# A change to a kernel

A Trainium2 kernel in raw Bass. Each change is traced through the code before it is run; then its result is given, and at the end why.

## The inputs

From the reference program:

~~~python
kernel_name = 'mk_adj_resnorm_d2_adj_r2_55b89d'
~~~

The reference program's inputs, by name, type and shape:

~~~text
x: float32 [8, 1024, 384]
adj: float32 [8, 1024, 1024]
L0_gnn_wq: float32 [384, 384]
L0_gnn_bq: float32 [384]
L0_gnn_wk: float32 [384, 384]
L0_gnn_bk: float32 [384]
L0_gnn_wv: float32 [384, 384]
L0_gnn_bv: float32 [384]
L0_gnn_wo: float32 [384, 384]
L0_gnn_bo: float32 [384]
L0_gnn_w1: float32 [384, 1536]
L0_gnn_b1: float32 [1536]
L0_gnn_w2: float32 [1536, 384]
L0_gnn_b2: float32 [384]
L0_gnn_alpha1: float32 [384]
L0_gnn_gamma1: float32 [384]
L0_gnn_alpha2: float32 [384]
L0_gnn_gamma2: float32 [384]
L1_gnn_Wq: float32 [384, 384]
L1_gnn_bq: float32 [384]
L1_gnn_Wk: float32 [384, 384]
L1_gnn_bk: float32 [384]
L1_gnn_Wv: float32 [384, 384]
L1_gnn_bv: float32 [384]
L1_gnn_beta: float32 []
~~~

## The kernel

This version passes the check below. Parts that the changes do not touch are left out, as marked.

~~~python
from contextlib import ExitStack
import concourse.bass as bass
from concourse import mybir
F32 = mybir.dt.float32
F32R = mybir.dt.float32r
ALU = mybir.AluOpType
ACT = mybir.ActivationFunctionType
P = 128
B, N, D = 8, 1024, 384
FF = 1536
QT = N // P
KT = D // P
CH = 512
NC = N // CH
TPC = CH // P
FT = FF // P
HEADS = (8, 12)
HD = (D // HEADS[0], D // HEADS[1])
GROUP = (2, 4)
VCOL = (64, 32)
RMS_EPS, LN_EPS = 1e-6, 1e-5
MASKED = -9e15
BIG = 3.0e38
STEPS = [QT * h for h in HEADS]
STEP0 = [0, STEPS[0]]
NSTEP = sum(STEPS)
GROUPS = [STEPS[l] // GROUP[l] for l in (0, 1)]
GROUP0 = [0, GROUPS[0]]
NGROUP = sum(GROUPS)
QK = 2 * KT
FIRST_UNITS = [("x", k, 0) for k in range(KT)] + [("qk", u, 0) for u in range(2)]
UNITS = (FIRST_UNITS + [("v", t, 0) for t in range(2)]
# ... lines 33 to 39 left out
PROJ = len(UNITS[0])
SPLIT = PROJ - QT
VLATE = PROJ - TPC
LATE = (4, 3)
PE_LATE = ({-3: (0, 1), -1: (2, 3)}, {-3: (1,), -2: (2, 3)})
DVE_LATE = ({-2: (0, 1), -1: (2,), 0: (3,)}, {-3: (1,), -2: (2, 3)})
NEXT = KT + 2
TR = 2 * NC * KT
HU = NC * FT
LAST = 4
HIDDEN_AHEAD = 3
YS = HU - LAST - 1
ROOTS = 4 * QT
AHEAD = 3
TS = AHEAD + 1
PTS = 8
AS = 2
ADJ_USES = QT // AS
NORM_STEPS = (6, 10, 14)
NORM_LAST = (7, 8, 9)
def done(l, kind, i, c):
    return UNITS[l].index((kind, i, c)) + 1
def splits_through(l, n):
    return sum(kind != "v" for kind, _, _ in UNITS[l % 2][0:n + 1])
def bank_of(l, n):
    if n >= VLATE - 2 * l:
        return (7, 4, 5, 6, 4, 7)[n - VLATE + 2] if l == 1 else (6, 4, 5, 7)[n - VLATE]
    return ((7, 4, 5, 6, 0, 1, 2, 3) if l == 1 else (2, 3, 0, 1, 4, 5, 6, 7))[n % 8]
def last_in_bank(l, n, bank):
    return max((m for m in range(n) if bank_of(l, m) == bank), default=None)
def head_tile(h):
    return h // (P // HD[1])
EXTRA = HEADS[0] - 2
TAIL = 64 - HD[0]
def pair_col(is_k, part, pair):
    return ((2 * is_k + part) * HEADS[0] // 2 + pair) * N
def stack_col(is_k, h):
    return (is_k * HEADS[1] + h) * N
STACK_ROWS = (((0, 0), (1, 32)), ((0, 0), (1, 64)))
SHIFTED_TO = (64, 32)
HELPED = (5, 12)
SHIFTS = {("qk", 3, 1): 0, ("qk", 4, 1): 1, ("qk", 5, 1): 2}
COPIES = ([(u, 1, (0, 1)) for u in range(QK)],
          [(u, 0, (part,)) for part in range(2) for u in range(4)]
          + [(u, 1, (part,)) for u in range(QK) for part in range(2)])
BIASES = 2 * 4 + 2 + 2
def halved(layer, m):
    return layer == 1 and m <= 1
def stack_dmas(layer, m, is_k):
    moves = []
    for c in range(NC if halved(layer, m) else 1):
        if layer == 0:
            for half in range(2):
                for part in range(2):
                    moves.append((64 * half + HD[0], TAIL, part, pair_col(is_k, part, HEADS[0] // 2 - 1),
                                  64 * half + TAIL * m, c))
        else:
            for j in range(P // HD[1]):
                for part, row in STACK_ROWS[is_k]:
                    moves.append((j * HD[1], HD[1], part, stack_col(is_k, m * (P // HD[1]) + j), row, c))
    a, b = HELPED
    return [move + (int((i + 1) * a // b > i * a // b and not (halved(layer, m) and move[-1] == 0)),)
            for i, move in enumerate(moves)]
def stack_sem(layer, m, is_k):
    if (layer, m) == (1, 1):
        return 3 + is_k
    return 2 if (layer, m, is_k) == (1, KT - 1, 1) else is_k
def staged(layer, m, s, queue):
    tiles = [(l, i) for l in range(layer + 1) for i in range(KT if l < layer else m + 1)]
    return 16 * sum(d[-1] == queue for l, i in tiles for w in range(2) if stack_sem(l, i, w) == s
                    for d in stack_dmas(l, i, w))
def gnn_kernel(nc, x, adj, wq0, bq0, wk0, bk0, wv0, bv0, wo, bo, w1, b1, w2, b2, al1, ga1, al2, ga2,
               wq1, bq1, wk1, bk1, wv1, bv1, beta, out):
    with ExitStack() as ctx:
        def sb(name, shape, dt=F32, at=ctx):
            return at.enter_context(nc.sbuf_tensor(name, shape, dt))
        def sem(name):
            return ctx.enter_context(nc.semaphore(name))
        def dram(name, shape):
            return nc.dram_tensor(name, shape, F32, kind="Internal").ap()
        d_qk = dram("split_qk", [2, KT, 2, P, 2 * KT * P])
        d_v = dram("split_v", [2, P, 2 * KT * D])
        d_o = dram("split_o", [P, 2 * KT * D])
        d_ff = dram("split_ff", [FT, P, 2 * 2 * KT * P])
        X = sb("X", [P, QT, D])
        O = sb("O", [P, QT, D])
        V = sb("V", [P, QT, D])
        bvb = sb("bvb", [P, 2, D])
        rowsc = sb("rowsc", [P, 6, D])
        bo_b, b2_b, al1_b, ga1_b, al2_b, ga2_b = (rowsc[:, i, :] for i in range(6))
        small = sb("small", [P, 4 * KT + FT + 4])
        bqk = small[:, 0:4 * KT].rearrange("p (l w m) -> p l w m", l=2, w=2)
# ... lines 132 to 136 left out
        OT = sb("OT", [P, 2, P])
        stat = sb("stat", [P, QT, 13])
        first = ExitStack()
        sb("below_R0", [P, 16 * N], at=first)
        R0 = sb("R0", [P, KT * D], at=first)
        sb("below_T0", [P, 4 * N - KT * D], at=first)
        T0 = sb("T0", [P, TS, N], at=first)
        first.close()
        arena = sb("arena", [P, 24 * N], F32R)
# ... lines 146 to 152 left out
        PT = sb("PT", [P, PTS, QT, P], at=attn)
        T = sb("T", [P, TS, N], at=attn)
        sb("below_wqk", [P, P + P], at=attn)
        maskt = sb("maskt", [P, N], at=attn)
        A = sb("A", [P, AS, N], at=attn)
        attn.close()
        ffn = ExitStack()
        hT = sb("hT", [P, LAST, 2, CH], F32R, ffn)
        xT1 = sb("xT1", [P, NC, 2, KT, CH], F32R, ffn)
        sb("below_wos", [P, 2 * KT * D], at=ffn)
        wos = sb("wos", [P, 2, KT, D], F32R, ffn)
        ffn.close()
        hs = V[:, 0:KT, :].rearrange("p k n -> p (k n)")[:, 0:2 * CH].rearrange("p (i n) -> p i n", i=2)
        sq = V[:, KT, :]
        ps = ctx.enter_context(nc.psum_tensor("ps", [P, 8, CH], F32))
        def f32(ap):
            return ap.bitcast(F32)
        raw = [r_.rearrange("p k n -> p (k n)") for r_ in (V[:, 0:KT, :], V[:, KT:2 * KT, :], O[:, 0:KT, :])]
        consts_in = sem("consts_in")
        bias_in = sem("bias_in")
        ident_zero = sem("ident_zero")
        consts_ready = sem("consts_ready")
        pconst_ready = sem("pconst_ready")
        raw_in = [sem(f"raw_in{i}") for i in range(3)]
        w_scaled = sem("w_scaled")
        w_hi = sem("w_hi")
        w_lo = sem("w_lo")
        split_out = sem("split_out")
        bvb_in = sem("bvb_in")
        later_in = sem("later_in")
        later_step = sem("later_step")
        later_out = sem("later_out")
        x_in = [sem(f"x_in{t}") for t in range(QT)]
        wqk_in = [sem(f"wqk_in{i}") for i in range(4)]
        wv_in = sem("wv_in")
        proj_ready = sem("proj_ready")
        proj_hi = sem("proj_hi")
        proj_done = sem("proj_done")
        stacked = [[sem(f"stacked_{w}_{e}") for w in ("q", "k", "last", "mid_q", "mid_k")] for e in ("sync", "gpsimd")]
        shifted = [sem("shifted_q"), sem("shifted_k")]
        adj_in = [sem(f"adj_in{i}") for i in range(AS)]
        mask_step = sem("mask_step")
        mask_ready = sem("mask_ready")
        scores_ready = sem("scores_ready")
        sum_ready = sem("sum_ready")
        exp_ready = sem("exp_ready")
        pt_ready = sem("pt_ready")
        pt_evacA = sem("pt_evacA")
        pt_evacB = [sem("pt_evacB_vector"), sem("pt_evacB_scalar")]
        pv_ready = sem("pv_ready")
        ot_evac = sem("ot_evac")
        ob_half = sem("ob_half")
        ob_ready = sem("ob_ready")
        recip_ready = sem("recip_ready")
        norm_done = sem("norm_done")
        wo_in = sem("wo_in")
        ff_in = [sem(f"ff_in{f}") for f in range(FT)]
        tr_ready = sem("tr_ready")
        tr_hi = sem("tr_hi")
        tr_lo = sem("tr_lo")
        ao_ready = sem("ao_ready")
        xbo_ready = sem("xbo_ready")
# ... lines 215 to 237 left out
        def rows(w):
            return w.rearrange("(k p) n -> p k n", p=P)
        PIECES = []
        for l, (wq_, wk_, wv_) in enumerate(((wq0, wk0, wv0), (wq1, wk1, wv1))):
            order = "cols" if l else "pairs"
            PIECES.append((rows(wq_), float(HD[l]) ** -0.5, [d_qk[l, m, 0] for m in range(KT)], order))
# ... lines 244 to 247 left out
        for i in range(FT // KT):
            fs = range(i * KT, (i + 1) * KT)
            PIECES.append((rows(w1)[:, :, i * D:(i + 1) * D], None, [d_ff[f][:, 0:half] for f in fs], "cols"))
            PIECES.append((rows(w2)[:, i * KT:(i + 1) * KT, :], None, [d_ff[f][:, half:2 * half] for f in fs], "tiles"))
        PW = 2 * KT * D
        EARLY = 3
        LATER = [6, *range(7, len(PIECES)), 3, 4, 5]
        IN_START = 2
        def split_at():
            return arena[:, 16 * N + KT * D:16 * N + KT * D + PW]
        def third_unit(i):
            return arena[:, 20 * N + i * 2 * KT * P:20 * N + (i + 1) * 2 * KT * P]
        def raw_at(i):
            return raw[i] if i < EARLY else R0[:]
        def split_view(i, part):
            s = split_at()
            kind = PIECES[i][3]
            if kind == "cols":
                return s.rearrange("p (m h k c) -> p h k m c", m=KT, h=2, k=KT)[:, part]
            if kind == "rows":
                return s.rearrange("p (h k n) -> p h k n", h=2, k=KT)[:, part]
            return s.rearrange("p (f h n) -> p h f n", f=KT, h=2)[:, part]
        def raw_view(i):
            v = raw_at(i)
            if PIECES[i][3] == "cols":
                return v.rearrange("p (k m c) -> p k m c", k=KT, m=KT)
            return v.rearrange("p (k n) -> p k n", k=KT)
        def split_parts(i, part):
# ... lines 276 to 281 left out
            for a in range(2):
                pair = heads[:, :, 0:EXTRA * HD[0]].rearrange("p k (m a c) -> p a k m c", a=2, c=HD[0])[:, a]
                tail = heads[:, :, (EXTRA + a) * HD[0]:(EXTRA + a + 1) * HD[0]].rearrange("p k (m c) -> p k m c", c=TAIL)
                for src, at in ((pair, slice(64 * a, 64 * a + HD[0])), (tail, slice(64 * a + HD[0], 64 * (a + 1)))):
                    out_.append((units[:, :, :, at], src[:, :, 0:2, :]))
                    out_.append((third[:, :, at], src[:, :, 2, :]))
            return out_
        def piece_outs(i):
            return len(PIECES[i][2])
        EARLY_OUT = 16 * sum(piece_outs(i) for i in range(EARLY))
        def later_out_through(k):
            return 16 * sum(piece_outs(i) for i in LATER[0:k + 1])
        def stack(is_k, h):
            c = stack_col(is_k, h)
            return arena[0:96, c:c + N]
        def half_rows(is_k, part, h):
            r, c = 64 * (h % 2), pair_col(is_k, part, h // 2)
            return arena[r:r + HD[0], c:c + N]
        def v_cols(layer, h):
            return slice(h * HD[layer], (h + 1) * HD[layer])
        def last_of_group(layer, s):
            return s < STEPS[layer] and s % GROUP[layer] == GROUP[layer] - 1
        def wait_alone(eng, sem_, value):
            eng.wait_ge(sem_, value)
            eng.sem_inc(waits_passed, 1)
        def unit_weights(sp, l, u):
            sp.dma_start(f32(wqk[:, u % 4, :]), d_qk[l, u // 2, u % 2]).then_inc(wqk_in[u % 4], 16)
        def first_weights(sp, l, units):
            for u in units:
                if u < 2:
                    unit_weights(sp, l, u)
            sp.dma_start(f32(wv[:]).rearrange("p h k n -> p (h k n)"), d_v[l]).then_inc(wv_in, 16)
            for u in units:
                if u >= 2:
                    unit_weights(sp, l, u)
        def store_and_next(sp, b, t):
            sp.wait_ge(x_free, b * QT + t + 1)
            nb = (b + 1) % B
            sp.dma_start(X[:, t, :], x[nb, t * P:(t + 1) * P, :]).then_inc(x_in[t], 16)
            sp.wait_ge(out_ready, b * QT + t + 1)
            sp.dma_start(out[b, t * P:(t + 1) * P, :], O[:, t, :]).then_inc(out_done[t], 16)
        def copy_stacks(eng, b, l, u, chunk, parts, mine):
            m, is_k = u // 2, u % 2
            cols = slice(chunk * CH, (chunk + 1) * CH) if halved(l, m) else slice(0, N)
            n = done(l, "qk", u, chunk)
            if l == 1 and m == KT - 1 and parts == (0,):
                for queue in range(2):
                    wait_alone(eng, stacked[queue][3 + is_k], b * staged(1, KT - 1, 3 + is_k, queue) + staged(1, 1, 3 + is_k, queue))
                wait_alone(eng, shifted[is_k], b * KT + 2)
            if parts == (0,):
                wait_alone(eng, proj_hi, b * 2 * SPLIT + l * SPLIT + splits_through(l, n - 1))
            else:
                wait_alone(eng, proj_done, b * 2 * PROJ + l * PROJ + n)
            for row, n, part, col, at, c, queue in stack_dmas(l, m, is_k):
                if queue == mine and part in parts and (c == chunk or not halved(l, m)):
                    eng.dma_start(f32(arena[at:at + n, col + cols.start:col + cols.stop]),
                                  f32(staging(l, u, part)[row:row + n, cols])
                                  ).then_inc(stacked[queue][stack_sem(l, m, is_k)], 16)
        def shift_unit(copy, u):
            is_k, at = u % 2, SHIFTED_TO[u % 2]
            for j in range(P // HD[1]):
                col = stack_col(is_k, u // 2 * (P // HD[1]) + j)
                mm = copy(arena[at:at + HD[1], col:col + N], f32(staging(1, u, 0)[j * HD[1]:(j + 1) * HD[1], :]))
            mm.then_inc(shifted[is_k], 1)
        def wait_stacks(eng, b, l, m, is_k):
            s_ = stack_sem(l, m, is_k)
            for s in (is_k, 2) if s_ == 2 else (s_,):
                for queue in range(2):
                    eng.wait_ge(stacked[queue][s], b * staged(1, KT - 1, s, queue) + staged(l, m, s, queue))
        def o_space(i):
            return O[:].rearrange("p t n -> p (t n)")[:, i * N:(i + 1) * N]
        def staging(l, u, part):
            if l != 1:
                return arena[:, pair_col(u % 2, part, u // 2):pair_col(u % 2, part, u // 2) + N]
            if u // 2 == 1:
                c = stack_col(u % 2, HEADS[1] - 2 + part)
                return arena[:, c:c + N]
            if u != QK - 1:
                return stg[:, u % 2, part, :]
            return o_space(2 * part).bitcast(F32R)
        def adj_rows(l, t):
            return o_space(1) if l == 1 and t == 0 else A[:, (t + 1 - l) % AS, :]
        def t_slot(l, s):
            if l == 0:
                return T0[:, s % TS, :]
            return PT[:, 2 + s, :, :].rearrange("p k q -> p (k q)") if s < 2 else T[:, s % TS, :]
        def pt_slot(i):
            return (i + PTS // 2) % PTS
        def acts_b(l, i):
            return i % 4 == 1 if l == 1 else i % 2 == 1
        def scores_at(l, i):
            ahead = ((3,), (3, 4), (), (3,))[i % 4] if l == 1 else (AHEAD,)
            return [i + a for a in ahead if i + a < STEPS[l]]
        def exps_at(l, i):
            ahead = ((2,), (2, 3), (), (2,))[i % 4] if l == 1 and i >= 0 else (2,)
            return [i + a for a in ahead if i + a < STEPS[l]]
        def products_at(l, i):
            g = (i - l) // GROUP[l] - 1
            return g if (i - l) % GROUP[l] == 0 and 0 <= g < GROUPS[l] else None
        def t_bank(i, part):
            return 4 + (2 * i + part) % 3
        def pt_half(l, i, part):
            dst, src = PT[:, pt_slot(i), :, :], ps[:, t_bank(i, part), :]
            if l == 0:
                return dst[:, :, part * 64:part * 64 + 64], src.rearrange("p (k q) -> p k q", k=QT)
            return dst[:, part * 4:part * 4 + 4, :], src.rearrange("p (k q) -> p k q", k=4)
        def evacs_b(l, i, by):
            return sum(acts_b(l, j) == by for j in range(i))
        def wait_evac_b(eng, b, l, i, by):
            count = sum(evacs_b(l_, STEPS[l_], by) for l_ in (0, 1))
            eng.wait_ge(pt_evacB[by], b * count + l * evacs_b(0, STEPS[0], by) + evacs_b(l, i, by))
        def copied_at(l, i):
            G = GROUP[l]
            return i // G - 1 if G < i < STEPS[l] + G and i % G == G - 1 else None
        def scaled_at(l, i):
            return copied_at(l, i - l)
        def rms(link, b, idx, t, gain):
            nc.vector.wait_ge(rms_ready, b * 2 * QT + idx + 1)
            link(nc.vector.scalar_tensor_tensor(out=O[:, t, :], in0=O[:, t, :], scalar=stat[:, t, 2:3], in1=gain,
                                                op0=ALU.mult, op1=ALU.mult))
        def row_stats(src, t):
            nc.vector.bn_stats(stat[:, t, 4:10], src).then_inc(stats_step, 1)
        def row_variance(b, idx, t):
            wait_alone(nc.vector, stats_step, b * 2 * QT + idx + 1)
            nc.vector.bn_aggr(stat[:, t, 10:12], stat[:, t, 4:10]).then_inc(var_ready, 1)
        def norms_at(i):
            tiles = [(t, NORM_LAST if t == QT - 1 else NORM_STEPS) for t in range(QT)]
            return [(t, part) for t, after in tiles for part in range(3) if i == (t + 1) * HEADS[1] - 1 + after[part]]
        def layer_norm(b, src, dst, idx, t):
            nc.vector.wait_ge(ln_ready, b * 2 * QT + idx + 1)
            return nc.vector.tensor_scalar(dst, src, stat[:, t, 10:11], stat[:, t, 12:13], ALU.subtract, ALU.mult)
        def inverse_root(pool, b, n, src, eps, dst):
            nc.gpsimd.tensor_tensor(src, src, eps, ALU.add).then_inc(root_step, 1)
            pool.wait_ge(root_step, b * ROOTS + n)
            return nc.gpsimd.tensor_tensor(dst, src, powc, ALU.pow)
        def lo_tr(dve, b, k):
            c, kt = k % (NC * KT) // KT, k % KT
            dve.wait_ge(tr_hi, b * TR + k + 1)
            dve.tensor_tensor(xT1[:, c, 1, kt, :], ps[:, tr_bank(k), :], f32(xT1[:, c, 0, kt, :]), ALU.subtract
                              ).then_inc(tr_lo, 1)
        def tail_sum(dve, b, t):
            dve.wait_ge(pre2_ready, b * QT + t + 1)
            dve.wait_ge(y_rows, b * QT + t + 1)
            dve.tensor_tensor(O[:, t, :], ps[:, t % TPC, 0:D], O[:, t, :], ALU.add).then_inc(res_ready, 1)
        def tail_norms(dve, b, link, t):
            rms(link, b, QT + t, t, al2_b)
            dve.wait_ge(pool_step, b * QT + t + 1)
            link(dve.tensor_tensor(O[:, t, :], O[:, t, :], X[:, t, :], ALU.add))
            row_stats(O[:, t, :], t)
            row_variance(b, t, t)
        def tail_end(dve, b, t):
            layer_norm(b, O[:, t, :], X[:, t, :], t, t).then_inc(x_ready, 1)
        def lo_unit(dve, b, l, n):
            kind, i, c = UNITS[l % 2][n]
            src, sl = ps[:, bank_of(l, n), :], slice(c * CH, (c + 1) * CH)
            if kind == "v":
                dve.wait_ge(proj_ready, b * 2 * PROJ + l * PROJ + n + 1)
                dve.tensor_tensor(V[:, i, :], src[:, 0:D], bvb[:, l, :], ALU.add).then_inc(proj_done, 1)
                return
            splits = splits_through(l, n)
            dve.wait_ge(proj_hi, b * 2 * SPLIT + l * SPLIT + splits)
            if kind == "x":
                dve.tensor_tensor(xT[:, 1, i, sl], src, f32(xT[:, 0, i, sl]), ALU.subtract).then_inc(proj_done, 1)
            else:
                m, is_k = i // 2, i % 2
                if (l, i, c) == (1, QK - 1, 0):
                    dve.wait_ge(mask_ready, b * QT + 1)
                dve.scalar_tensor_tensor(
                    out=staging(l, i, 1)[:, sl], in0=src, scalar=bqk[:, l % 2, is_k, m:m + 1],
                    in1=f32(staging(l, i, 0)[:, sl]), op0=ALU.add, op1=ALU.subtract).then_inc(proj_done, 1)
        def feed_forward(b, link):
            dve = nc.vector
# ... lines 454 to 456 left out
            def x1(t):
                rms(link, b, t, t, al1_b)
                dve.tensor_tensor(O[:, t, :], O[:, t, :], ga1_b, ALU.add).then_inc(x1_ready, 1)
# ... lines 460 to 493 left out
        def tr_bank(k):
            if k < NC * KT:
                return k
            return (7, 0, 1)[k % KT] if k < NC * KT + KT else 7
        def ao_bank(t):
            return (6 + t) % 8
        def transposed_unit(pe, k):
            c, kt = k % (NC * KT) // KT, k % KT
            for j in range(TPC):
                mm = pe.transpose(ps[:, tr_bank(k), j * P:(j + 1) * P], O[:, c * TPC + j, kt * P:(kt + 1) * P], ident[:])
            mm.then_inc(tr_ready, 1)
        block = ctx.enter_context(nc.Block())
        @block.sync
        def _(sp):
            for i in range(EARLY):
                sp.dma_start(raw[i].rearrange("p (k n) -> p k n", k=KT), PIECES[i][0]).then_inc(raw_in[i], 16)
            for t in range(QT):
                sp.dma_start(X[:, t, :], x[0, t * P:(t + 1) * P, :]).then_inc(x_in[t], 16)
            for i in range(EARLY):
                sp.wait_ge(w_lo, i + 1)
                if i == 2:
                    sp.dma_start(d_v[0], f32(wv[:]).rearrange("p h k n -> p (h k n)")).then_inc(split_out, 16)
                else:
                    for m in range(KT):
                        src = wqk[:, 2 * m + i, :] if m < 2 else third_unit(i)
                        sp.dma_start(d_qk[0, m, i], f32(src)).then_inc(split_out, 16)
            with nc.Fori(0, B, engines=[sp.engine], hint_back_edge=True) as b:
                for l in (0, 1):
                    if l == 1:
                        wait_alone(sp, later_out, later_out_through(len(LATER) - 1))
                        sp.wait_ge(ao_ready, b * QT + QT)
                        for u in range(4):
                            unit_weights(sp, l, u)
                        sp.dma_start(f32(wv[:]).rearrange("p h k n -> p (h k n)"), d_v[l]).then_inc(wv_in, 16)
                    for u, c, parts in COPIES[l]:
                        copy_stacks(sp, b, l, u, c, parts, 0)
                        if l == 1 and (u, c, parts) == (3, 0, (0,)):
                            sp.wait_ge(x_ready, b * QT + QT)
                            sp.dma_start(adj_rows(l, 0), adj[b, 0:P, :]).then_inc(adj_in[0], 16)
                        if u + 4 < QK and c == 1 and 1 in parts:
                            if l == 0:
                                wait_alone(sp, split_out, EARLY_OUT)
                            sp.wait_ge(proj_ready, b * 2 * PROJ + l * PROJ + done(l, "qk", u, 1))
                            unit_weights(sp, l, u + 4)
                        if u == 3 and c == NC - 1 and 1 in parts:
                            sp.dma_start(adj_rows(l, l), adj[b, l * P:(l + 1) * P, :]).then_inc(adj_in[l], 16)
                    for t in range(1 + l, QT):
                        if t >= AS:
                            sp.wait_ge(sum_ready, b * NSTEP + STEP0[l] + (t - AS + 1) * HEADS[l])
                        sp.dma_start(adj_rows(l, t), adj[b, t * P:(t + 1) * P, :]).then_inc(adj_in[t % AS], 16)
                        if l == 1 and t >= 3:
                            store_and_next(sp, b, t - 3)
                    if l == 0:
                        wait_alone(sp, later_out, later_out_through(0))
                        sp.wait_ge(sum_ready, b * NSTEP + STEPS[0])
                        sp.dma_start(f32(wos[:]).rearrange("p h k n -> p (h k n)"), d_o).then_inc(wo_in, 16)
                        wait_alone(sp, later_out, later_out_through(len(LATER) - 1))
                        sp.wait_ge(scores_ready, b * NSTEP + STEPS[0])
                        for f in range(FT):
# ... lines 553 to 570 left out
            for t in range(QT):
                sp.wait_ge(x_in[t], 16 * (B + 1))
        @block.gpsimd
        def _(pool):
            nc.gpsimd.memset(ident[:], 0.0).then_inc(ident_zero, 1)
            pool.wait_ge(ident_zero, 1)
            nc.gpsimd.affine_select(out=ident[:], in_=ident[:], compare_op=ALU.not_equal, fill=1.0, base=0,
                                    pattern=[[-1, P]], channel_multiplier=1).then_inc(consts_ready, 1)
            nc.gpsimd.memset(powc, -0.5).then_inc(pconst_ready, 1)
            nc.gpsimd.memset(epsr, RMS_EPS).then_inc(pconst_ready, 1)
            nc.gpsimd.memset(epsl, LN_EPS).then_inc(pconst_ready, 1)
            for w, r in enumerate((bq0, bk0)):
                for a in range(2):
                    pool.dma_start(bqk[64 * a:64 * a + HD[0], 0, w, :],
                                   r[0:EXTRA * HD[0]].rearrange("(m a p) -> a p m", a=2, p=HD[0])[a],
                                   allow_slow_non_contiguous=True).then_inc(bias_in, 16)
                    pool.dma_start(bqk[64 * a + HD[0]:64 * (a + 1), 0, w, :],
                                   r[(EXTRA + a) * HD[0]:(EXTRA + a + 1) * HD[0]].rearrange("(m p) -> p m", p=TAIL),
                                   allow_slow_non_contiguous=True).then_inc(bias_in, 16)
            for w, r in enumerate((bq1, bk1)):
                pool.dma_start(bqk[:, 1, w, :], r.rearrange("(m p) -> p m", p=P),
                               allow_slow_non_contiguous=True).then_inc(bias_in, 16)
            pool.dma_start(b1c, b1.rearrange("(m p) -> p m", p=P), allow_slow_non_contiguous=True).then_inc(bias_in, 16)
            pool.dma_start(betac, beta.partition_broadcast(P)).then_inc(bias_in, 16)
            pool.wait_ge(x_in[TPC - 1], 16)
            for i, r in enumerate((bv0, bv1)):
                pool.dma_start(bvb[:, i, :], r.partition_broadcast(P)).then_inc(bvb_in, 16)
            steps = [0]
            def step(ins):
                steps[0] += 1
                ins.then_inc(later_step, 1)
                wait_alone(pool, later_step, steps[0])
            def fetch(k):
                pool.dma_start(R0[:].rearrange("p (k n) -> p k n", k=KT), PIECES[LATER[k]][0]).then_inc(later_in, 16)
            def split_later(k):
                i = LATER[k]
                wait_alone(pool, later_in, 16 * (k + 1))
                if PIECES[i][1] is not None:
                    step(nc.gpsimd.tensor_scalar(R0[:], R0[:], PIECES[i][1], None, ALU.mult))
                if k > 0:
                    wait_alone(pool, later_out, later_out_through(k - 1))
                (hi, src), = split_parts(i, 0)
                (lo, _), = split_parts(i, 1)
                step(nc.gpsimd.tensor_copy(hi, src))
                step(nc.gpsimd.tensor_tensor(lo, src, f32(hi), ALU.subtract))
                if k + 1 < len(LATER):
                    fetch(k + 1)
                parts = split_at().rearrange("p (d n) -> p d n", d=piece_outs(i))
                for d, dst in enumerate(PIECES[i][2]):
                    pool.dma_start(dst, f32(parts[:, d, :])).then_inc(later_out, 16)
            fetch(0)
            for i, r in enumerate((bo, b2, al1, ga1, al2, ga2)):
                pool.dma_start(rowsc[:, i, :], r.partition_broadcast(P)).then_inc(consts_in, 16)
            for k in range(IN_START):
                split_later(k)
            pool.wait_ge(consts_in, 16 * 6)
            pool.wait_ge(bias_in, 16 * BIASES)
            nc.gpsimd.tensor_tensor(ga2_b, ga2_b, bo_b, ALU.subtract).then_inc(pconst_ready, 1)
            pool.wait_ge(pconst_ready, 4)
            pool.wait_ge(split_out, EARLY_OUT)
            def one_pass(b, first):
                for u, c, parts in COPIES[0]:
                    copy_stacks(pool, b, 0, u, c, parts, 1)
                for t in range(QT):
                    nc.gpsimd.tensor_tensor(X[:, t, :], X[:, t, :], bo_b, ALU.add).then_inc(xbo_ready, 1)
                if first:
                    for k in range(IN_START, len(LATER)):
                        split_later(k)
                for t in range(QT):
                    pool.wait_ge(sq_ready, b * 2 * QT + t + 1)
                    inverse_root(pool, b, t + 1, stat[:, t, 0:1], epsr, stat[:, t, 2:3]).then_inc(rms_ready, 1)
                pool.wait_ge(h_lo, b * HU + 3)
                for t in range(QT):
                    nc.gpsimd.tensor_tensor(X[:, t, :], X[:, t, :], ga2_b, ALU.add).then_inc(pool_step, 1)
                for t in range(QT):
                    pool.wait_ge(tr_ready, b * TR + NC * KT + (t // TPC + 1) * KT)
                    nc.gpsimd.tensor_tensor(O[:, t, :], O[:, t, :], b2_b, ALU.add).then_inc(pre2_ready, 1)
                n = QT
                for c in range(NC):
                    for t in range(c * TPC, (c + 1) * TPC):
                        n += 1
                        pool.wait_ge(sq_ready, b * 2 * QT + QT + t + 1)
                        inverse_root(pool, b, n, stat[:, t, 0:1], epsr, stat[:, t, 2:3]).then_inc(rms_ready, 1)
                    for t in range(c * TPC, (c + 1) * TPC):
                        n += 1
                        pool.wait_ge(var_ready, b * 2 * QT + t + 1)
                        inverse_root(pool, b, n, stat[:, t, 11:12], epsl, stat[:, t, 12:13]).then_inc(ln_ready, 1)
                def mask(t):
                    rows_, m = adj_rows(1, t), maskt[:]
                    if t == 1:
                        pool.wait_ge(proj_ready, b * 2 * PROJ + PROJ + done(1, "qk", QK - 1, 1))
                    pool.wait_ge(mask_ready, b * QT + t)
                    wait_alone(pool, adj_in[t % AS], b * 32 * ADJ_USES + 16 * (ADJ_USES + t // AS + 1))
                    nc.gpsimd.tensor_scalar(m, rows_, 0.0, MASKED, ALU.is_le, ALU.mult).then_inc(mask_step, 1)
                    wait_alone(pool, mask_step, b * 2 * (QT - 1) + 2 * t - 1)
                    nc.gpsimd.tensor_scalar(rows_, rows_, betac[:, 0:1], None, ALU.mult).then_inc(mask_step, 1)
                    pool.wait_ge(mask_step, b * 2 * (QT - 1) + 2 * t)
                    nc.gpsimd.tensor_tensor(rows_, rows_, m, ALU.add).then_inc(mask_ready, 1)
                for u, c, parts in COPIES[1]:
                    copy_stacks(pool, b, 1, u, c, parts, 1)
                for t in range(1, QT + 2):
                    if t < QT:
                        mask(t)
                    if t >= 2:
                        pool.wait_ge(norm_done, b * NGROUP + GROUP0[1] + (t - 1) * (HEADS[1] // GROUP[1]))
                        nc.gpsimd.tensor_tensor(O[:, t - 2, :], O[:, t - 2, :], X[:, t - 2, :], ALU.add).then_inc(x_free, 1)
                        pool.wait_ge(var_ready, b * 2 * QT + QT + t - 1)
                        inverse_root(pool, b, 3 * QT + t - 1, stat[:, t - 2, 11:12], epsl,
                                     stat[:, t - 2, 12:13]).then_inc(ln_ready, 1)
            one_pass(0, True)
            with nc.Fori(1, B, engines=[pool.engine], hint_back_edge=True) as b:
                one_pass(b, False)
        @block.scalar
        def _(act):
            scaled = 0
            for i in range(EARLY):
                act.wait_ge(raw_in[i], 16)
                if PIECES[i][1] is not None:
                    nc.scalar.mul(raw[i], raw[i], PIECES[i][1]).then_inc(w_scaled, 1)
                    scaled += 1
                    act.wait_ge(w_scaled, scaled)
# ... lines 692 to 698 left out
            def hi_unit(b, l, n):
                kind, i, c = UNITS[l % 2][n]
                if kind == "v":
                    return
                act.wait_ge(proj_ready, b * 2 * PROJ + l * PROJ + n + 1)
                src, sl = ps[:, bank_of(l, n), :], slice(c * CH, (c + 1) * CH)
                if kind == "x":
                    nc.scalar.copy(xT[:, 0, i, sl], src).then_inc(proj_hi, 1)
                else:
# ... lines 708 to 713 left out
                    if l == 1 and UNITS[1][n] in SHIFTS:
                        sm = SHIFTS[UNITS[1][n]]
                        act.wait_ge(proj_hi, b * 2 * SPLIT + l * SPLIT + splits_through(l, done(1, "qk", 2 * sm, 1) - 1))
                        if sm == KT - 1:
                            wait_stacks(act, b, l, 1, 0)
# ... lines 719 to 722 left out
            def hi_tr(b, k):
                act.wait_ge(tr_ready, b * TR + k + 1)
                nc.scalar.copy(xT1[:, k % (NC * KT) // KT, 0, k % KT, :], ps[:, tr_bank(k), :]).then_inc(tr_hi, 1)
            with nc.Fori(0, B, engines=[act.engine], hint_back_edge=True) as b:
                for l in (0, 1):
                    for n in range(KT if l else NEXT, PROJ):
                        hi_unit(b, l, n)
                    n = STEPS[l]
                    for i in range(-2, n + GROUP[l] + 2):
                        g = copied_at(l, i)
                        if g is not None:
                            act.wait_ge(pv_ready, b * NGROUP + GROUP0[l] + g + 1)
                            if g >= 2:
# ... lines 736 to 762 left out
                        def square(idx, t):
                            act.wait_ge(res_ready, b * 2 * QT + idx + 1)
                            if idx >= 1:
                                act.wait_ge(sq_ready, b * 2 * QT + idx)
                            nc.scalar.activation(sq, O[:, t, :], ACT.Square, scale=float(D) ** -0.5,
                                                 accum_out=stat[:, t, 0:1]).then_inc(sq_ready, 1)
# ... lines 769 to 797 left out
        def _(dve):
# ... lines 799 to 809 left out
            LINKS = QT * 3 + 1
            with nc.Fori(0, B, engines=[dve.engine], hint_back_edge=True) as b:
                chain = [0]
                def link(ins):
                    chain[0] += 1
                    ins.then_inc(dve_step, 1)
                    dve.wait_ge(dve_step, b * LINKS + chain[0])
                for l in (0, 1):
                    for n in range(KT if l else NEXT, PROJ - LATE[l]):
                        lo_unit(dve, b, l, n)
                        if l == 1 and UNITS[1][n] in SHIFTS:
                            sm = SHIFTS[UNITS[1][n]]
                            dve.wait_ge(proj_hi, b * 2 * SPLIT + l * SPLIT + splits_through(l, done(1, "qk", 2 * sm + 1, 1) - 1))
                            if sm == KT - 1:
                                wait_stacks(dve, b, 1, 1, 1)
                                dve.wait_ge(shifted[1], b * KT + 2)
                            shift_unit(dve.tensor_copy, 2 * sm + 1)
                        if l == 1 and n == PROJ - QT:
                            dve.wait_ge(adj_in[0], b * 32 * ADJ_USES + 16 * (ADJ_USES + 1))
                            link(dve.tensor_scalar(o_space(2), adj_rows(1, 0), 0.0, MASKED, ALU.is_le, ALU.mult))
# ... lines 830 to 833 left out
                    for i in range(-AHEAD, n + 1 + max(G, NORM_LAST[-1])):
                        g = scaled_at(l, i)
                        if g is not None:
                            t, h0 = g * G // HEADS[l], g * G % HEADS[l]
                            dve.wait_ge(recip_ready, b * NGROUP + GROUP0[l] + g + 1)
# ... lines 839 to 860 left out
                        for v in DVE_LATE[l].get(i, ()):
                            lo_unit(dve, b, l, VLATE + v)
                        if 0 <= i < n and not acts_b(l, i):
                            dve.wait_ge(pt_ready, b * 2 * NSTEP + 2 * (STEP0[l] + i) + 2)
                            if i >= PTS:
# ... lines 866 to 870 left out
                        if i == n:
                            for k in range(KT):
                                if l == 0:
                                    lo_tr(dve, b, k)
                                else:
                                    lo_unit(dve, b, 2, k)
                        last = i - 1 - l
                        if last >= 0 and last_of_group(l, last):
                            g = last // G
                            t, h0 = g * G // HEADS[l], g * G % HEADS[l]
                            dve.wait_ge(exp_ready, b * NSTEP + STEP0[l] + last + 1)
                            nc.vector.reciprocal(rsum[:, t, h0:h0 + G], rsum[:, t, h0:h0 + G]).then_inc(recip_ready, 1)
                        if l == 1 and i in (n + 3, n + 5):
# ... lines 884 to 897 left out
        def _(pe):
            pe.wait_ge(consts_ready, 1)
            def split_product(dst, a_hi, a_lo, b_hi, b_lo, first, last):
                pe.matmul(dst, a_hi, b_hi, start=first, stop=False)
                pe.matmul(dst, a_hi, b_lo, start=False, stop=False)
                return pe.matmul(dst, a_lo, b_hi, start=False, stop=last)
            def project(b, l, n):
                kind, i, c = UNITS[l % 2][n]
                at = bank_of(l, n)
                bank = ps[:, at, :]
                before = last_in_bank(l, n, at)
                if before is not None:
                    pe.wait_ge(proj_done, b * 2 * PROJ + l * PROJ + before + 1)
                elif l == 1:
                    if 1 <= n <= 3:
                        pe.wait_ge(h_hi, b * HU + HU - 3 + n)
                    elif at < 4:
                        pe.wait_ge(res_ready, b * 2 * QT + QT + TPC + at + 1)
                if kind == "x":
                    for j in range(TPC):
# ... lines 918 to 924 left out
                elif kind == "qk":
# ... lines 926 to 928 left out
                    if i == 0:
                        pe.wait_ge(proj_done, b * 2 * PROJ + l * PROJ + done(l % 2, "x", KT - 1, c))
                    w = wqk[:, i % 4, :].rearrange("p (h k c) -> p h k c", h=2, k=KT)
                    sl = slice(c * CH, (c + 1) * CH)
# ... lines 933 to 957 left out
            def pair_scores(b, s, c):
                t, h = s // HEADS[0], s % HEADS[0]
                if c == 0:
                    if s >= 2:
                        pe.wait_ge(sum_ready, b * NSTEP + s)
                    if t == 0 and h < EXTRA:
                        pe.wait_ge(proj_done, b * 2 * PROJ + done(0, "qk", h + 1, 1))
                    elif t == 0:
                        for q in range(2):
                            wait_stacks(pe, b, 0, KT - 1, q)
                sl = slice(c * CH, (c + 1) * CH)
                for p, (qp, kp) in enumerate(((0, 0), (1, 0), (0, 1))):
                    for j in range(2):
                        mm = pe.matmul(ps[:, 2 * j + c, :], half_rows(0, qp, h + j)[:, t * P:(t + 1) * P],
# ... lines 972 to 974 left out
            def turn_rows(b, g, j):
                at = slice(64 * j, 64 * j + 64)
                if j == 0:
                    wait_alone(pe, ot_evac, b * NGROUP + g + 1)
                else:
                    wait_alone(pe, ob_half, b * GROUPS[0] + g + 1)
                pe.transpose(ps[:, 7, at], OT[at, g % 2, :], ident[at, at]).then_inc((ob_half, ob_ready)[j], 1)
            def turn_step(b, i):
                for part in range(2):
                    if 2 * i + part < 3:
                        pe.wait_ge(proj_done, b * 2 * PROJ + 1 + last_in_bank(0, PROJ, t_bank(i, part)))
                if i >= 2:
                    wait_evac_b(pe, b, 0, i - 1, acts_b(0, i - 2))
# ... lines 988 to 990 left out
                for k in range(QT):
                    for j in range(2):
                        at = slice(64 * j, 64 * j + 64)
                        mm = pe.transpose(ps[:, t_bank(i, j), k * 64:(k + 1) * 64],
                                          t_slot(0, i)[at, k * P:(k + 1) * P], ident[at, at])
                        if k == QT - 1:
                            mm.then_inc(pt_ready, 1)
            for n in range(NEXT):
                project(0, 0, n)
            with nc.Fori(0, B, engines=[pe.engine], hint_back_edge=True) as b:
                for l in (0, 1):
                    for n in range(KT if l else NEXT, PROJ - LATE[l]):
                        project(b, l, n)
                    n, G, vc = STEPS[l], GROUP[l], VCOL[l]
                    pe.wait_ge(proj_done, b * 2 * PROJ + l * PROJ + 1 + max(last_in_bank(l, VLATE, a) for a in range(4)))
                    for i in range(-AHEAD, n + G + 2):
                        s = i + AHEAD
# ... lines 1008 to 1017 left out
                        if l == 1 and 0 <= i < n:
                            pe.wait_ge(exp_ready, b * NSTEP + STEP0[l] + i + 1)
                            for part in range(2):
                                if 2 * i + part < 3:
                                    pe.wait_ge(proj_done, b * 2 * PROJ + l * PROJ + 1 + last_in_bank(l, PROJ, t_bank(i, part)))
                                if part == 0 and i >= 2:
                                    wait_evac_b(pe, b, l, i - 1, acts_b(l, i - 2))
# ... lines 1025 to 1034 left out
                        if l == 0 and i >= 0:
                            for c in range(NC):
                                if g is not None:
                                    turn_rows(b, g, c)
                                if s < n and s % 2 == 0:
                                    pair_scores(b, s, c)
                        elif g is not None:
                            pe.wait_ge(ot_evac, b * NGROUP + GROUP0[l] + g + 1)
                            pe.transpose(ps[:, 7, 0:P], OT[:, g % 2, :], ident[:]).then_inc(ob_ready, 1)
# ... lines 1044 to 1054 left out
                        g = products_at(l, i)
                        if g is not None:
                            pe.wait_ge(pt_evacA, b * NSTEP + STEP0[l] + (g + 1) * G)
                            for by in range(2):
# ... lines 1059 to 1061 left out
                            else:
                                pe.wait_ge(proj_done, b * 2 * PROJ + (l + 1) * PROJ)
                            for k in range(QT):
                                for j in range(G):
# ... lines 1066 to 1070 left out
                    def last_banks_read():
                        pe.wait_ge(norm_done, b * NGROUP + GROUP0[l] + GROUPS[l])
                    if l == 1:
                        last_banks_read()
                    if l == 0:
# ... lines 1076 to 1093 left out
                        def hidden(k):
# ... lines 1095 to 1107 left out
                            mm.then_inc(h_ready, 1)
                        def result(k, tiles):
                            c, f = k // FT, k % FT
                            w = arena[:, f * 2 * half + half:(f + 1) * 2 * half].rearrange("p (h n) -> p h n", h=2)
                            for j in tiles:
                                if c > 0 and f == 0:
                                    pe.wait_ge(res_ready, b * 2 * QT + QT + (c - 1) * TPC + j + 1)
                                sl = slice(j * P, (j + 1) * P)
                                mm = split_product(ps[:, j, 0:D], hT[:, k % LAST, 0, sl], hT[:, k % LAST, 1, sl],
                                                   w[:, 0, :], w[:, 1, :], f == 0, f == FT - 1)
                                if f == FT - 1:
                                    mm.then_inc(y_rows, 1)
                            return mm
# ... lines 1121 to 1143 left out
_INS = ['x', 'adj'] + ['L0_gnn_' + n for n in _L0] + ['L1_gnn_' + n for n in _L1]
def kernel(**inputs):
# ... lines 1146 to 1151 left out
    for name in _INS:
# ... lines 1153 to 1156 left out
        args.append(nc.dram_tensor(f"in_{name}", a.shape, _mybir.dt.from_np(a.dtype), kind="ExternalInput").ap())
    o = nc.dram_tensor("out_0", (B, N, D), _mybir.dt.float32, kind="ExternalOutput").ap()
# ... lines 1159 to 1162 left out
~~~

## The check

Each version is built for the chip and then run in the instruction-level simulator with its race detector on. The run must end, and the outputs must be finite and agree with the reference within bounds. A version can fail by a data race, a semaphore race, a deadlock, NaN or inf, wrong values, a read of memory that it has not written, or a refusal by the build. The simulator fills memory that was never written with NaN and refuses most reads of bytes that still belong to an earlier tile.

## Change 1, to the kernel above

~~~diff
--- before.py
+++ after.py
@@ -77,7 +77,6 @@
     return (is_k * HEADS[1] + h) * N
 STACK_ROWS = (((0, 0), (1, 32)), ((0, 0), (1, 64)))
 SHIFTED_TO = (64, 32)
-HELPED = (5, 12)
 SHIFTS = {("qk", 3, 1): 0, ("qk", 4, 1): 1, ("qk", 5, 1): 2}
 COPIES = ([(u, 1, (0, 1)) for u in range(QK)],
           [(u, 0, (part,)) for part in range(2) for u in range(4)]
@@ -97,17 +96,14 @@
             for j in range(P // HD[1]):
                 for part, row in STACK_ROWS[is_k]:
                     moves.append((j * HD[1], HD[1], part, stack_col(is_k, m * (P // HD[1]) + j), row, c))
-    a, b = HELPED
-    return [move + (int((i + 1) * a // b > i * a // b and not (halved(layer, m) and move[-1] == 0)),)
-            for i, move in enumerate(moves)]
+    return moves
 def stack_sem(layer, m, is_k):
     if (layer, m) == (1, 1):
         return 3 + is_k
     return 2 if (layer, m, is_k) == (1, KT - 1, 1) else is_k
-def staged(layer, m, s, queue):
+def staged(layer, m, s):
     tiles = [(l, i) for l in range(layer + 1) for i in range(KT if l < layer else m + 1)]
-    return 16 * sum(d[-1] == queue for l, i in tiles for w in range(2) if stack_sem(l, i, w) == s
-                    for d in stack_dmas(l, i, w))
+    return 16 * sum(len(stack_dmas(l, i, w)) for l, i in tiles for w in range(2) if stack_sem(l, i, w) == s)
 def gnn_kernel(nc, x, adj, wq0, bq0, wk0, bk0, wv0, bv0, wo, bo, w1, b1, w2, b2, al1, ga1, al2, ga2,
                wq1, bq1, wk1, bk1, wv1, bv1, beta, out):
     with ExitStack() as ctx:
@@ -188,7 +184,7 @@
         proj_ready = sem("proj_ready")
         proj_hi = sem("proj_hi")
         proj_done = sem("proj_done")
-        stacked = [[sem(f"stacked_{w}_{e}") for w in ("q", "k", "last", "mid_q", "mid_k")] for e in ("sync", "gpsimd")]
+        stacked = [sem(f"stacked_{w}") for w in ("q", "k", "last", "mid_q", "mid_k")]
         shifted = [sem("shifted_q"), sem("shifted_k")]
         adj_in = [sem(f"adj_in{i}") for i in range(AS)]
         mask_step = sem("mask_step")
@@ -320,23 +316,22 @@
             sp.dma_start(X[:, t, :], x[nb, t * P:(t + 1) * P, :]).then_inc(x_in[t], 16)
             sp.wait_ge(out_ready, b * QT + t + 1)
             sp.dma_start(out[b, t * P:(t + 1) * P, :], O[:, t, :]).then_inc(out_done[t], 16)
-        def copy_stacks(eng, b, l, u, chunk, parts, mine):
+        def copy_stacks(eng, b, l, u, chunk, parts):
             m, is_k = u // 2, u % 2
             cols = slice(chunk * CH, (chunk + 1) * CH) if halved(l, m) else slice(0, N)
             n = done(l, "qk", u, chunk)
             if l == 1 and m == KT - 1 and parts == (0,):
-                for queue in range(2):
-                    wait_alone(eng, stacked[queue][3 + is_k], b * staged(1, KT - 1, 3 + is_k, queue) + staged(1, 1, 3 + is_k, queue))
+                wait_alone(eng, stacked[3 + is_k], b * staged(1, KT - 1, 3 + is_k) + staged(1, 1, 3 + is_k))
                 wait_alone(eng, shifted[is_k], b * KT + 2)
             if parts == (0,):
                 wait_alone(eng, proj_hi, b * 2 * SPLIT + l * SPLIT + splits_through(l, n - 1))
             else:
                 wait_alone(eng, proj_done, b * 2 * PROJ + l * PROJ + n)
-            for row, n, part, col, at, c, queue in stack_dmas(l, m, is_k):
-                if queue == mine and part in parts and (c == chunk or not halved(l, m)):
+            for row, n, part, col, at, c in stack_dmas(l, m, is_k):
+                if part in parts and (c == chunk or not halved(l, m)):
                     eng.dma_start(f32(arena[at:at + n, col + cols.start:col + cols.stop]),
                                   f32(staging(l, u, part)[row:row + n, cols])
-                                  ).then_inc(stacked[queue][stack_sem(l, m, is_k)], 16)
+                                  ).then_inc(stacked[stack_sem(l, m, is_k)], 16)
         def shift_unit(copy, u):
             is_k, at = u % 2, SHIFTED_TO[u % 2]
             for j in range(P // HD[1]):
@@ -346,8 +341,7 @@
         def wait_stacks(eng, b, l, m, is_k):
             s_ = stack_sem(l, m, is_k)
             for s in (is_k, 2) if s_ == 2 else (s_,):
-                for queue in range(2):
-                    eng.wait_ge(stacked[queue][s], b * staged(1, KT - 1, s, queue) + staged(l, m, s, queue))
+                eng.wait_ge(stacked[s], b * staged(1, KT - 1, s) + staged(l, m, s))
         def o_space(i):
             return O[:].rearrange("p t n -> p (t n)")[:, i * N:(i + 1) * N]
         def staging(l, u, part):
@@ -526,7 +520,7 @@
                             unit_weights(sp, l, u)
                         sp.dma_start(f32(wv[:]).rearrange("p h k n -> p (h k n)"), d_v[l]).then_inc(wv_in, 16)
                     for u, c, parts in COPIES[l]:
-                        copy_stacks(sp, b, l, u, c, parts, 0)
+                        copy_stacks(sp, b, l, u, c, parts)
                         if l == 1 and (u, c, parts) == (3, 0, (0,)):
                             sp.wait_ge(x_ready, b * QT + QT)
                             sp.dma_start(adj_rows(l, 0), adj[b, 0:P, :]).then_inc(adj_in[0], 16)
@@ -629,8 +623,6 @@
             pool.wait_ge(pconst_ready, 4)
             pool.wait_ge(split_out, EARLY_OUT)
             def one_pass(b, first):
-                for u, c, parts in COPIES[0]:
-                    copy_stacks(pool, b, 0, u, c, parts, 1)
                 for t in range(QT):
                     nc.gpsimd.tensor_tensor(X[:, t, :], X[:, t, :], bo_b, ALU.add).then_inc(xbo_ready, 1)
                 if first:
@@ -666,8 +658,6 @@
                     nc.gpsimd.tensor_scalar(rows_, rows_, betac[:, 0:1], None, ALU.mult).then_inc(mask_step, 1)
                     pool.wait_ge(mask_step, b * 2 * (QT - 1) + 2 * t)
                     nc.gpsimd.tensor_tensor(rows_, rows_, m, ALU.add).then_inc(mask_ready, 1)
-                for u, c, parts in COPIES[1]:
-                    copy_stacks(pool, b, 1, u, c, parts, 1)
                 for t in range(1, QT + 2):
                     if t < QT:
                         mask(t)
~~~

### Trace

1. The diff hunk by hunk.
 - `HELPED` is deleted.
 - `stack_dmas` returns 6-tuples with no queue field.
 - `staged(layer, m, s)` counts every copy instead of one queue's copies.
 - `stacked` becomes one list of five semaphores in place of two lists of five.
 - `copy_stacks` loses `mine`, `queue` and the per-queue wait loop. The destination is still `arena`, the source `staging(l, u, part)`.
 - `wait_stacks` waits on one semaphore per index.
 - The SP call drops its last argument.
 - `one_pass` on gpsimd loses the `COPIES[0]` loop ahead of the `X += bo_b` adds, and the `COPIES[1]` loop ahead of the `mask` loop.

2. Tuple shape and counts. `for row, n, part, col, at, c in stack_dmas(...)` unpacks six fields, and both `moves.append` calls build six. In layer 0 each (m, is_k) gives 2·2 = 4 moves. In layer 1 it gives P // HD[1] = 4 heads times 2 rows = 8, doubled to 16 for m ≤ 1. Per batch:
 - index 0: 3·4 + 16 + 8 = 36 copies, 576
 - index 1: 12 + 16 = 28 copies, 448
 - index 2: 8 copies, 128
 - indices 3 and 4: 16 copies each, 256

 SP issues exactly these. For halved tiles, chunk 0 gives 8 and chunk 1 gives 8. For the others, `c` is 0 and `not halved` lets every part through once. `b * staged(1, KT - 1, s)` is the whole earlier batch, so the totals agree.

3. Can a wait on a merged semaphore be met by the wrong copies? The Trainium skill's DMA page warns that several DMAs in flight on one semaphore can fill an intermediate count. PE's layer 0 wait is for m = KT-1, the full layer 0 total of 192 on index 0 in batch 0. The next increments on that index are layer 1 copies, which SP reaches only after `sp.wait_ge(ao_ready, b * QT + QT)`, and therefore after layer 0 scores. For layer 1, m = 1 has its own indices 3 and 4, and the last k tile has index 2. On index 0, the m = 2 q copies follow the `shifted[0]` wait. The target for m = 0 is 192 + 256 = 448. Its PE-side use is in left-out `head_scores`, so whether anything waits for 448 while m = 2 copies are in flight cannot be fully decided here. The hunk leaves the index assignment unchanged.

4. Can SP stall without Pool's share? SP already carried every wait in `copy_stacks`: `proj_hi`, `proj_done`, `shifted` and the index 3/4 waits. The last of these needs copies that SP issued earlier in `COPIES[1]`: units 2 and 3, chunk 0, then chunk 1, come before units 4 and 5 in each list's part order. For part 0, chunk 1, the list visits u = 0..5 before any (u, 1, (1,)). So at u = 4 with parts (0,), SP waits for `staged(..., 3)`, all 16 copies of tile m = 1, q.

5. Test of that: index 3 needs 4 part-0 and 4 part-1 copies of each chunk. The expression `[... for part in range(2) for u in range(4)] + [(u, 1, (part,)) for u in range(QK) for part in range(2)]` has `u` outermost in the second half, so (2,1,(0,)), (2,1,(1,)), (3,1,(0,)), (3,1,(1,)) all precede (4,1,(0,)). Step 4's ordering is corrected: all 16 copies are issued before the wait, so SP is not waiting on itself.

6. Waits lost with the `COPIES[0]` loop on Pool. Each call had `wait_alone(eng, proj_done, b * 2 * PROJ + l * PROJ + n)` with n = `done(0, "qk", u, 1)`, parts being (0, 1), for u = 0..5. Chunk 1 of a qk unit follows the x units of chunk 1: `pe.wait_ge(proj_done, ... done(l % 2, "x", KT - 1, c))` at i == 0. So these waits put Pool behind the x units, and hence behind the loading of X. They ran even on calls in which Pool issued no copy.

7. What now stands ahead of the first add? Question: does anything order `nc.gpsimd.tensor_tensor(X[:, t, :], X[:, t, :], bo_b, ALU.add)` after the load of X[:, t, :]? In batch 0 the loads are `sp.dma_start(X[:, t, :], x[0, ...]).then_inc(x_in[t], 16)` for t = 0..7. Pool's printed waits before `one_pass(0, True)` are:
 - `x_in[TPC - 1]`, that is x_in[3] ≥ 16
 - `ident_zero`, `later_step`, `later_in`, `later_out`
 - `consts_in`, `bias_in`, `pconst_ready`
 - `split_out` ≥ EARLY_OUT

 SP issues the split stores after `w_lo` without waiting on any `x_in`. The weight splits behind `w_lo` are partly left out. The Trainium skill's DMA page says completion is not FIFO per issuing engine and that the completion semaphore is the ordering available. Pool waits on none of x_in[4] to x_in[7] by name on this path.

8. Batch 1 without the prologue. At the end of batch 0, Pool's t = QT + 1 = 9 trip adds X[:, 7, :] into O[:, 7, :], raises `x_free` to 8, waits `var_ready`, and runs `inverse_root`. Then `one_pass(1, False)` begins with the X adds at t = 0, with no wait. SP, in `store_and_next`, waits `x_free` ≥ 8 and only then issues the load of x[1] rows into X[:, 7, :]. Pool waits on no `x_in` from there to its add on X[:, 7, :]. `var_ready` concerns O's statistics from DVE, not the new load. The DMA write and Pool's read-modify-write of X[:, 7, :] are therefore unordered, on printed lines alone.

9. The other side: PE reads X for the x units (body of `project` kind "x" left out, rows c·4..c·4+3 by `TPC`). Pool no longer waits for `proj_done`, so it may add `bo_b` before or during those transposes. This would also put biased values into the projections. The exact reads are unseen, and step 8 does not need them.

10. Waits lost with the `COPIES[1]` loop. `mask(1)` still waits `proj_ready` for the last qk unit, then `mask_ready` and `adj_in`. The store into O[:, 0, :] follows `norm_done`, late in the batch. No further gap shows here.

11. Weighing. The merged counts and SP's order hold. The removed Pool loop also carried the only printed waits that kept `X += bo_b` behind the X loads. In batch 1 the add on X[:, 7, :] is plainly unordered with its load. Pool's access and the DMA write overlap whatever the timing, so the race detector should report it. Wrong sums would be a later consequence. The forecast is a data race on X.

Verdict before the run: it fails with a data race (chance of passing: 3 in 100).

### Result

The version failed with a data race.

~~~text
RaceCondition: Single-core race (core 0)
WRITE(X) without proper synchronization with prior op READ(X) which is PE instruction #1, but this WRITE is only synchronized with PE instructions through #0.
Prior Instruction I-6826 :  PE Matmult wait:S[x_in0]>=16 out=[dt.float32@ps_set+1024:[[4096, 128], [1, 128]]] in=[dt.float32@ident_set:[[128, 128], [1, 128]], dt.float32@X_set:[[3072, 128], [1, 128]]] start_tensor_calc=True stop_tensor_calc=True is_transpose=True tile_size=(128, 128) tile_position=(0, 0) 
Current Instruction I-671 :  PL TensorTensor wait:S[split_out]>=112 out=[dt.float32@X_set:[[3072, 128], [1, 384]]] in=[dt.float32@X_set:[[3072, 128], [1, 384]], dt.float32@rowsc_set:[[2304, 128], [1, 384]]] op=AluOpType.add  update:S[xbo_ready]++1
~~~

## Trying a fix

Steps 6 and 9 found it: PE instruction I-6826, a transpose, reads X, and Pool's I-671, the `bo_b` add waiting only for `split_out` at 112, writes it. A repair can restore the `proj_done` wait before the adds; the deleted copies need not return.

~~~diff
--- before.py
+++ after.py
@@ -624,4 +624,5 @@
             pool.wait_ge(split_out, EARLY_OUT)
             def one_pass(b, first):
+                wait_alone(pool, proj_done, b * 2 * PROJ + done(0, "qk", QK - 1, 1))
                 for t in range(QT):
                     nc.gpsimd.tensor_tensor(X[:, t, :], X[:, t, :], bo_b, ALU.add).then_inc(xbo_ready, 1)
~~~

Unit 5's weights are loaded after unit 0 of chunk 1, which itself follows the chunk 1 x units, so the count puts all reads and loads of X before the adds. Pool waited for the same count before the change, so no new deadlock is expected. The remaining risk lies in the lost layer 1 waits and the merged semaphores; `mask(1)` keeps its `proj_ready` wait, and the stack counts balance. Chance of passing: 88 in 100.

The patched version passed the check.

The run confirms that the restored wait closes the reported race and that no second fault follows under this check; the patched version was not run on a chip. The patch cures the fault with more order than the adds need: it holds Pool until the last qk unit, as the kernel before the change did. Waiting for `done(0, "x", KT - 1, 1)` should suffice for the transposes; the order of the chunk 1 units in `UNITS` is left out. The forecast's "all reads and loads" leans on the left-out body of `project`.

## Why change 1 failed

The deciding rule is in the Trainium skill's overview: engines run unsynchronized except through semaphores. Before the change the `proj_done` waits inside `copy_stacks` protected these adds. PE's reads wait for the loads, so one wait behind the x units orders both. A chip would be harmed: PE can read biased rows, or a later load can overwrite the sum (not run).

The trace in hindsight. Step 6 decided it by listing the lost `proj_done` waits. The headline pair in step 11 was DMA against Pool; the message names PE's read, which step 9 held only as a side remark resting on left-out `project` lines. The message settles that doubt.

Step 4, "the list visits u = 0..5 before any (u, 1, (1,))", is false: (0, 1, (1,)) follows (0, 1, (0,)). Step 5 corrects it.

Step 8, "on printed lines alone", is false: printed `store_and_next(sp, b, t - 3)` reaches only tile 4. For tile 7 the argument rests on left-out lines, and no run tested it.

Step 6, "They ran even on calls in which Pool issued no copy", is false of these calls: in layer 0 `HELPED` gives Pool the third of each call's four moves, so each of the six calls issued one copy. The waits would have run without it, so the argument stands.

Step 11, "the only printed waits", is false: `x_in[TPC - 1]` covers tile 3 in batch 0.

Step 2's 576, 448, 128 and 256 recount correctly. Step 3's `head_scores` remained unseen; the patched version passed with the merged semaphores.

To carry over. When a loop of DMA copies moves off an engine's queue, list every wait inside it and check which later accesses on that engine, here the in-place writes `X += bo_b`, relied on those waits to follow other engines' accesses or a DMA, here PE's reads and the loads.
